# A change to a kernel

A Trainium2 kernel in raw Bass. Each change is traced through the code before it is run; then its result is given, and at the end why.

## The inputs

From the reference program:

~~~python
kernel_name = 'mk_prb_d1_jaxref_r4_9ba0bd'
~~~

The reference program's inputs, by name, type and shape:

~~~text
L0_attn_hidden_states: float32 [1, 2048, 512]
L0_attn_Wq: float32 [512, 384]
L0_attn_Wk: float32 [512, 384]
L0_attn_Wv: float32 [512, 768]
L0_attn_Wa: float32 [512, 6]
L0_attn_Wb: float32 [512, 6]
L0_attn_Wg: float32 [512, 768]
L0_attn_Wo: float32 [768, 512]
L0_attn_conv_wq: float32 [384, 4]
L0_attn_conv_wk: float32 [384, 4]
L0_attn_conv_wv: float32 [768, 4]
L0_attn_A_log: float32 [6]
L0_attn_dt_bias: float32 [6]
L0_attn_norm_weight: float32 [128]
L0_ffn_gate_cp: float32 [8134]
L0_ffn_up_cp: float32 [8134]
L0_ffn_down_cp: float32 [8134]
~~~

## The kernel

This version passes the check below. Parts that the changes do not touch are left out, as marked.

~~~python
import concourse.bass as bass
from concourse import mybir
from contextlib import ExitStack
import numpy as np
F32 = mybir.dt.float32
F16 = mybir.dt.float16
BF16 = mybir.dt.bfloat16
U8 = mybir.dt.uint8
ALU = mybir.AluOpType
ACT = mybir.ActivationFunctionType
T_ALL, D = 2048, 512
HB = D // 128
ST = 512
NST = T_ALL // ST
CH = 128
NCH = ST // CH
NH, DK, DV = 6, 64, 128
NPAIR = NH // 2
KD, VD = NH * DK, NH * DV
TAPS = 4
NQK = 2 * KD // 128
NV = VD // 128
# ... lines 23 to 29 left out
W_SCALE = 64.0
# ... lines 31 to 41 left out
NSTG = 4
KQ_HEADS = ((0, 2), (1, 3), (4,), (5,))
def spline_shapes():
# ... lines 45 to 47 left out
    first = i.reshape(NCOL, 128)[:, 0]
# ... lines 49 to 53 left out
    hi = powers.astype(np.float16)
    lo = (powers - hi).astype(np.float16)
# ... lines 56 to 62 left out
def group_shapes(knot, start, powers, step):
# ... lines 64 to 84 left out
    hi = basis.astype(np.float16)
    own = kn[member].transpose(1, 0, 2).reshape(128, NG, 1)
    before = (own > sample.reshape(1, NG, NW)).reshape(128, NG * NW)
# ... lines 88 to 94 left out
    def val(self, per, n):
        assert self.first() or self.off * per + n > 0
        return self.off * per + n if self.reg is None else self.reg * per + (self.off * per + n)
    def idx(self):
        return self.off if self.reg is None else self.reg + self.off
    def first(self):
        return self.reg is None and self.off == 0
# ... lines 102 to 106 left out
        self.at, self.n = at, 0
# ... lines 108 to 145 left out
    for bank, u in order:
# ... lines 147 to 203 left out
class PoolCubics:
# ... lines 205 to 211 left out
        self.half, self.one = P.phalf[:, 0:1].unsqueeze(1).unsqueeze(1).broadcast_to(shape), P.ones[:, 0:NCR]
# ... lines 213 to 216 left out
    def slopes(self, pool):
# ... lines 218 to 221 left out
        link(pool, tt(out=self.frac[:, 1, :], in0=self.frac[:, 0, :], in1=self.one, op=ALU.subtract))
        link(pool, tt(out=t1, in0=p1, in1=p2, op=ALU.subtract))
        link(pool, tt(out=t2, in0=p3, in1=p0, op=ALU.subtract))
# ... lines 225 to 228 left out
        link(pool, tt(out=t2, in0=p2, in1=p0, op=ALU.subtract))
# ... lines 230 to 233 left out
        link(pool, tt(out=t1, in0=p0, in1=t1, op=ALU.subtract))
# ... lines 235 to 237 left out
        link(pool, tt(out=c2, in0=t1, in1=t2, op=ALU.subtract))
# ... lines 239 to 258 left out
class Preparation:
    def __init__(self, nc, A, scr, P, sb, sem, stage, control, turns, exact, halves, T1):
# ... lines 261 to 263 left out
        self.nw, self.nw_s = sb("nw", [128, 1]), sb("nw_s", [128, 1])
# ... lines 265 to 278 left out
        self.staged = [sem(f"staged{i}") for i in range(NSTG)]
        self.ab_in, self.small_in, self.hi_done, self.lo_done = sem("ab_in"), sem("small_in"), sem("hi_done"), sem("lo_done")
        self.const_made, self.padded, self.gathered = sem("const_made"), sem("padded"), sem("gathered")
# ... lines 282 to 288 stand in the diff
    def parts(self, i):
        P = self.P
        if i < len(self.pieces):
            col = self.pieces[i][2]
            return (self.stage[i % NSTG].rearrange("p (b n) -> p b n", b=HB),
                    P.w_hi[:, :, col:col + 384], P.w_lo[:, :, col:col + 384])
        h0 = 3 * (i - len(self.pieces))
        return (self.stage[i % NSTG].rearrange("p (h n) -> p h n", h=3),
                P.wo_hi[:, h0:h0 + 3, :], P.wo_lo[:, h0:h0 + 3, :])
    @staticmethod
    def count(i):
        return i + 1 if i < 2 else i + 2
    def load_piece(self, eng, i):
        if i >= NSTG:
            eng.wait_ge(self.lo_done, self.count(i - NSTG))
        if i < len(self.pieces):
            w, c0, _ = self.pieces[i]
            src = w.rearrange("(b p) n -> p b n", p=128)[:, :, c0:c0 + 384]
        else:
            h0 = 3 * (i - len(self.pieces))
            src = self.A.Wo.rearrange("(h p) n -> p h n", p=128)[:, h0:h0 + 3, :]
        eng.dma_start(self.parts(i)[0], src).then_inc(self.staged[i % NSTG], 16)
# ... lines 311 to 313 left out
    def load_small(self, sp):
# ... lines 315 to 317 left out
        for b in range(NPAIR):
            for which, w in enumerate((A.cwk, A.cwq)):
                sp.dma_start(P.taps[:, NPAIR * which + b, :], w[128 * b:128 * b + 128, :]).then_inc(small_in, 16)
# ... lines 321 to 323 left out
    SMALL = 16 * (2 + 2 * NPAIR + 3)
# ... lines 325 to 332 left out
    def gather_control_points(self, sp, half):
# ... lines 334 to 336 left out
        for c0, c1, j0 in (runs[:middle], runs[middle:])[half]:
            src = bass.AP(tensor=scr.pad.tensor, offset=scr.pad.offset + j0,
                          ap=[[NCP + 3, 3], [1, 5], [1, c1 - c0]])
            sp.dma_start(scr.ctrl[:, :, c0:c1], src, allow_slow_non_contiguous=c1 - c0 == 1).then_inc(self.gathered, 16)
# ... lines 341 to 351 left out
    def decay_weights_high(self, act):
        act.wait_ge(self.ab_in, 32)
        self.nc.scalar.activation(self.P.wab_hi[:], self.ab_stage[:], ACT.Copy, scale=W_SCALE).then_inc(self.hi_done, 1)
    def piece_high(self, act, i):
        act.wait_ge(self.staged[i % NSTG], 16 * (i // NSTG + 1))
        src, hi, _ = self.parts(i)
        if i == len(self.pieces):
            act.wait_ge(self.small_in, self.SMALL)
# ... lines 360 to 365 stand in the diff
        act.wait_ge(self.small_in, self.SMALL)
        self.nc.scalar.activation(P.nega[:], P.nega[:], ACT.Exp).then_inc(self.nega_ready, 1)
        act.wait_ge(self.nega_ready, 1)
        self.nc.scalar.activation(P.nega[:], P.nega[:], ACT.Copy, scale=-1.0).then_inc(self.nega_ready, 1)
    def decay_weights_low(self, dve):
        dve.wait_ge(self.hi_done, 3)
        self.nc.vector.scalar_tensor_tensor(out=self.P.wab_lo[:], in0=self.ab_stage[:], scalar=W_SCALE, in1=self.P.wab_hi[:],
                                            op0=ALU.mult, op1=ALU.subtract).then_inc(self.lo_done, 1)
# ... lines 374 to 382 stand in the diff
        self.cubics.slopes(dve)
        self.cubics.curved(dve)
        self.cubics.shifted(dve)
    def coefficients_high(self, dve):
        self.nc.vector.tensor_scalar(self.dsp[:, 0], self.exact, W_SCALE / 2, None, ALU.mult).then_inc(self.coef_hi, 1)
    def coefficients_low(self, dve):
        dve.wait_ge(self.coef_hi, 1)
        self.nc.vector.scalar_tensor_tensor(out=self.dsp[:, 1], in0=self.exact, scalar=W_SCALE / 2, in1=self.dsp[:, 0],
                                            op0=ALU.mult, op1=ALU.subtract).then_inc(self.coef_lo, 1)
# ... lines 392 to 417 left out
def attend(nc, A, scr, P, zone, start, block, sem, nst=NST):
    uses, per = bank_uses()
    with ExitStack() as ctx:
        def sb(name, shape, dt=F32):
            return ctx.enter_context(nc.sbuf_tensor(name, shape, dt))
# ... lines 423 to 440 left out
        gC = sb("gC", [128, NCH, NPAIR])
# ... lines 442 to 447 left out
        kq = sb("kq", [128, NPAIR, 2, ST])
# ... lines 449 to 468 left out
        bank = [ctx.enter_context(nc.psum_tensor(f"bank{i}", [128, 512], F32)) for i in range(4)]
# ... lines 470 to 478 left out
        dve_step, t32_step = sem("dve_step"), sem("t32_step")
# ... lines 480 to 482 left out
        gm_ready, a_masked = sem("gm_ready"), sem("a_masked")
        taps_ready, tap_step, v_conv = sem("taps_ready"), sem("tap_step"), sem("v_conv")
        diag_ready, t_placed, w_placed = sem("diag_ready"), sem("t_placed"), sem("w_placed")
# ... lines 486 to 489 left out
        prep = Preparation(nc, A, scr, P, sb, sem,
                           [BA[:, 0, NCHH // 2 * i:NCHH // 2 * (i + 1), :].rearrange("p i c -> p (i c)") for i in range(2)]
                           + [V[:, NCH // 2 * i:NCH // 2 * (i + 1), :, :].rearrange("p c h d -> p (c h d)") for i in range(2)],
                           gate[:, NCH - 1, :], og_hi[:].rearrange("p h c -> p (h c)").bitcast(F32),
                           xr[:, 0, :], xr[:, 1, :], T1)
# ... lines 495 to 518 left out
        def _(pe):
# ... lines 520 to 629 left out
            def solve(s):
# ... lines 631 to 634 left out
                parts = [gate_parts(s, NCH - 1, h) for h in range(2)]
                for k in range(NCH + 3):
                    if k in (1, 3):
                        crossed(s, k)
                        next(parts[0])
# ... lines 640 to 659 left out
                    if k in (1, 2):
                        next(parts[0])
                    if k >= 4:
                        next(parts[1])
# ... lines 664 to 690 left out
                    if k == 4:
                        next(parts[1])
                    if k == 5:
                        v_transposes(s, NV - 1)
# ... lines 695 to 703 left out
            def down_weights(s, c):
                following = At(None, s.idx() + 1)
                before = {0: [(("vtr", NV - 1), s), (("gate", NCH - 1, 1), s)], 1: []}
                if c == 1:
                    pe.wait_ge(downs.picked, NCH * s.idx() + 1)
                for u, at in before.get(c, [(("ln", t), following) for t in range(2 * c - 4, 2 * c - 2)] if s.idx() < nst - 1 else []):
                    ready(pe, u, at)
                downs.polynomial(pe, NCH * s.idx() + c, SCRATCH)
            def recur(s, c):
                if c >= 1:
                    ready(pe, ("dS", c - 1), s)
                state_products(s, c, "KS", 0)
# ... lines 716 to 725 stand in the diff
                    ready(pe, ("KS", c, hf), s)
                    for h in range(hf, NH, 2):
                        ins = nc.tensor.matmul(ps[:, 128 * (h // 2):128 * (h // 2) + 128], W[:, ch(c, h), :], Rr[:, h, :], start=True, stop=True)
                    ins.then_inc(f, 1)
                if c >= 2 and s.idx() == nst - 1:
                    pe.wait_ge(downs.picked, NCH * s.idx() + c)
# ... lines 732 to 741 stand in the diff
                    ready(pe, ("U", c, hf), s)
                for h in range(NH):
# ... lines 744 to 747 left out
                pe.wait_ge(a_masked, s.val(NCH, c + 1))
# ... lines 749 to 755 left out
            def transpose_out(s, c):
                pe.wait_ge(og_ready, s.val(NCH, c + 1))
                for hf in range(2):
                    ps, f = claim(("OT", c, hf), s)
                    for h in range(3):
                        ins = nc.tensor.transpose(ps[:, 128 * h:128 * h + 128], O[:, c % 2, 2 * h + hf, :], P.ident[:])
                    ins.then_inc(f, 1)
            def project_out(s, c):
                if c < NCH - 1:
                    ps, f = claim(("WO", c), s)
                else:
                    ps, f = bank[LATE_BANK], late_full
                for hf in range(2):
                    ready(pe, ("OT", c, hf), s)
                for h in range(NH):
                    ins = split_product(ps[:], P.wo_hi[:, h, :], P.wo_lo[:, h, :], og_hi[:, h, :], og_lo[:, h, :], True,
                                        h == 0, h == NH - 1)
                ins.then_inc(f, 1)
            def local(s, blocks, before=None):
                for n in blocks:
                    block_products(s, n)
                if s.first():
                    pe.wait_ge(prep.lo_done, 5)
# ... lines 779 to 792 left out
                if s.first():
                    pe.wait_ge(prep.lo_done, 7)
                for n in range(NV):
# ... lines 796 to 805 left out
                if before is not None:
                    ready(pe, ("KQ", NCH - 1, LATE_BANK - 4), s)
                    project_out(before, NCH - 1)
# ... lines 809 to 813 left out
            pe.wait_ge(prep.lo_done, 1)
            for n in range(NPAIR):
                block_products(s0, n)
            pe.wait_ge(prep.lo_done, 3)
            decay_products(s0)
            local(s0, range(NPAIR, NQK))
            pe.wait_ge(prep.lo_done, 9)
            for r in range(nst - 1):
# ... lines 822 to 835 left out
                project_out(b, NCH - 2)
# ... lines 837 to 862 left out
        def _(dve):
# ... lines 864 to 872 left out
            def ln_moments(s):
                dve.wait_ge(ln_step, s.val(LN_STEPS, NCH))
                def link_ln(ins, n):
                    ins.then_inc(ln_step, 1)
                    dve.wait_ge(ln_step, s.val(LN_STEPS, NCH + n))
                link_ln(v.tensor_tensor(mv[:, :, 0], stats[:, :, 1], stats[:, :, 4], ALU.add), 1)
                link_ln(v.tensor_tensor(ln_d[:], stats[:, :, 1], stats[:, :, 4], ALU.subtract), 2)
                link_ln(v.tensor_tensor(mv[:, :, 1], stats[:, :, 2], stats[:, :, 5], ALU.add), 3)
                link_ln(v.tensor_scalar(mv[:, :, 0], mv[:, :, 0], 0.5, None, ALU.mult), 4)
                link_ln(v.tensor_tensor(ln_d[:], ln_d[:], ln_d[:], ALU.mult), 5)
                link_ln(v.tensor_scalar(mv[:, :, 1], mv[:, :, 1], 1.0 / D, EPS, ALU.mult, ALU.add), 6)
                v.scalar_tensor_tensor(out=mv[:, :, 1], in0=ln_d[:], scalar=0.25, in1=mv[:, :, 1],
                                       op0=ALU.mult, op1=ALU.add).then_inc(ln_stats, 1)
            def ln_apply(s, tiles):
                dve.wait_ge(ln_rstd, s.val(1, 1))
                for t in tiles:
                    v.tensor_scalar(xb[:, t, :], xb[:, t, :], mv[:, t, 0:1], rstd[:, t:t + 1],
                                    ALU.subtract, ALU.mult).then_inc(xn_ready, 1)
            def xn_parts(s, tiles):
                for t in tiles:
# ... lines 893 to 895 left out
                    v.tensor_tensor(x_lo[:, :, cols], ps[:].rearrange("p (b c) -> p b c", b=HB), x_hi[:, :, cols],
                                    ALU.subtract).then_inc(d, 1)
# ... lines 898 to 901 left out
            def decays(s):
# ... lines 903 to 906 left out
                link(v.scalar_tensor_tensor(out=z[:], in0=ab[:, :, 0:NH], scalar=1.0 / W_SCALE,
                                            in1=P.dtb[:].unsqueeze(1).broadcast_to([128, NCH, NH]), op0=ALU.mult, op1=ALU.add))
                link(v.tensor_scalar(nb[:], ab[:, :, NH:2 * NH], -1.0 / W_SCALE, None, ALU.mult))
# ... lines 910 to 917 left out
            def convolve(s, blocks):
                for i in range(TAPS):
                    for n in blocks:
# ... lines 921 to 924 left out
                        src = raw[:, n % 3, i:i + ST]
                        out = cv[:, n % 2, :]
                        w = P.taps[:, n, i:i + 1]
                        if i == 0:
                            ins = v.tensor_scalar(out, src, w, None, ALU.mult)
                        else:
                            dve.wait_ge(dve_step, last[n])
                            ins = v.scalar_tensor_tensor(out=out, in0=src, scalar=w, in1=out, op0=ALU.mult, op1=ALU.add)
# ... lines 933 to 950 left out
            def query_scales(s):
# ... lines 952 to 954 left out
                v.tensor_scalar(eq[:], ps[:, 0:NCHH], DK * EPS / W_SCALE ** 2, None, ALU.mult).then_inc(d, 1)
            def k_tokens(s, c):
                filled(dve, ("ktr", c), s)
                ps, d = out_of(("ktr", c))
# ... lines 959 to 964 stand in the diff
                    u = ("KQ", c, p)
# ... lines 966 to 995 left out
            def invert_blocks(s):
                cleared = s.val(T32_STEPS, 2)
# ... lines 998 to 1002 left out
                done_to = [cleared, cleared]
                tmp = bank[6]
                for j in range(SUB - 1):
# ... lines 1006 to 1020 left out
                    for k, c0, c1, prod in todo:
                        dve.wait_ge(t32_step, done_to[k])
                        rest = tv[:, j + 1:SUB, c0:c1]
                        done_to[k] = step(v.tensor_tensor(rest, rest, prod, ALU.subtract))
# ... lines 1025 to 1036 left out
            def solve(s, before, following):
                dve.wait_ge(v_conv, s.val(NV, NV - 1))
                for k in range(NCH + 3):
# ... lines 1040 to 1045 left out
                    if k == 0 and before is not None:
                        residual(before, NCH - 1)
                    c = k - 1
                    if 0 <= c < NCH:
# ... lines 1050 to 1055 left out
                        for even, odd in zip(EVEN, ODD):
                            ins = v.tensor_scalar(W[even, mine, odd], heads32(ps, even), -1.0, None, ALU.mult)
# ... lines 1058 to 1063 stand in the diff
                        ps, d = out_of(("Z2", c))
                        v.tensor_scalar(W[TOP, NH * c:NH * c + NH, BOTTOM], heads64(ps, TOP), -1.0, None,
# ... lines 1066 to 1070 left out
            def right_sides(s, c):
                if c == 0:
                    ready(dve, ("vtr", NV - 1), s)
# ... lines 1074 to 1082 left out
            def state(s, c):
# ... lines 1084 to 1086 left out
                for b in range(NPAIR):
# ... lines 1088 to 1098 left out
            def mean_squares(s, c):
                dve.wait_ge(ss_ready, s.val(NCH, c + 1))
                v.scalar_tensor_tensor(out=t6[:, c % 2, :], in0=ss[:, c % 2, :], scalar=1.0 / (DV * W_SCALE ** 2),
# ... lines 1102 to 1109 left out
            def og_part(s, c):
                for hf in range(2):
# ... lines 1112 to 1114 left out
                    v.tensor_tensor(og_lo[:, hs, :], heads3(ps), og_hi[:, hs, :], ALU.subtract).then_inc(d, 1)
            def residual(s, c):
# ... lines 1117 to 1123 left out
                v.scalar_tensor_tensor(out=xr[:, c % 2, :], in0=ps[:], scalar=W_SCALE ** -2, in1=xr[:, c % 2, :],
                                       op0=ALU.mult, op1=ALU.add).then_inc(d, 1)
            def local(s, before=None, following=None):
                if before is not None:
# ... lines 1128 to 1133 left out
                token_scales(s)
                for c in range(NCH):
# ... lines 1136 to 1143 stand in the diff
                if s.first():
                    prep.spline_cubics(dve)
                    clear_inversion(s)
                else:
                    last_diagonals(s)
                invert_blocks(s)
# ... lines 1150 to 1164 stand in the diff
                    xn_parts(following, range(2 * c - 4, 2 * c - 2))
                if c >= 1:
# ... lines 1167 to 1172 stand in the diff
                outputs(b, c)
                if c == 1:
                    og_part(b, c - 1)
            def outputs_end(b):
                mean_squares(b, NCH - 1)
                start.feature_lo(dve, s0, 4, bank[0])
# ... lines 1179 to 1184 left out
                start.feature_lo(dve, s0, 5, bank[1])
# ... lines 1186 to 1189 left out
            ln_moments(s0)
            ln_apply(s0, range(NCH))
            prep.piece_low(dve, 0)
            xn_parts(s0, range(NCH))
            prep.piece_low(dve, 1)
            prep.decay_weights_low(dve)
            prep.piece_low(dve, 2)
            prep.piece_low(dve, 3)
# ... lines 1198 to 1200 left out
            convolve(s0, (0, 1))
            decays(s0)
# ... lines 1203 to 1209 stand in the diff
                steps.start(s)
                for c in range(NCH):
# ... lines 1212 to 1221 left out
            for c in range(NCH):
                recur(b, c)
                if c == 2:
                    start.feature_lo(dve, s0, 0, bank[0])
                    start.feature_lo(dve, s0, 1, bank[1])
            outputs_end(b)
        @block.scalar
        def _(act):
            sc = nc.scalar
            def xn_high(s, tiles):
                if not s.first() and tiles[0] == 0:
                    act.wait_ge(spilled, s.val(32, 0))
                for t in tiles:
                    filled(act, ("ln", t), s)
                    ps, _ = out_of(("ln", t))
                    sc.activation(x_hi[:, :, CH * t:CH * t + CH], ps[:].rearrange("p (b c) -> p b c", b=HB),
                                  ACT.Copy).then_inc(xhi_ready, 1)
            def decays(s):
                act.wait_ge(ab_ready, s.val(1, 1))
                sc.activation(e1[:], az[:], ACT.Exp, scale=-1.0).then_inc(ab_exp, 1)
# ... lines 1242 to 1244 left out
            def gates(s, c, h):
# ... lines 1246 to 1252 left out
                sc.activation(gate[:, c, 384 * h:384 * h + 384], ps[:, 0:384], ACT.Silu, scale=1.0 / W_SCALE).then_inc(d, 1)
            def raw_out(s, n):
# ... lines 1255 to 1261 left out
                if not (s.first() and n < 3):
# ... lines 1263 to 1265 left out
                    else:
                        act.wait_ge(v_conv, s.val(NV, (n - 2 if n < 3 else n - NQK - 2)))
                sc.activation(raw[:, n % 3, TAPS - 1:], ps[:], ACT.Copy, scale=1.0 / W_SCALE).then_inc(d, 1)
            def v_taps(s, n):
# ... lines 1270 to 1272 left out
                if i >= 2:
                    act.wait_ge(v_conv, s.val(NV, i - 1))
                sc.activation(cv[:, n % 2, :], raw[:, n % 3, TAPS - 1:], ACT.Copy, scale=P.taps[:, n, TAPS - 1:TAPS]
# ... lines 1276 to 1282 left out
                for t in range(TAPS - 1):
                    sc.activation(tap_products[i % 2][:, t, :], raw[:, n % 3, t:t + ST], ACT.Copy,
                                  scale=P.taps[:, n, t:t + 1]).then_inc(taps_ready, 1)
            def v_tokens(s, n):
                u = ("vtr", n)
                filled(act, u, s)
# ... lines 1289 to 1294 stand in the diff
            def silu(s, n):
                if n < NQK:
                    act.wait_ge(cv_ready, s.val(NQK, n + 1))
                    dst = kq[:, n % NPAIR, n // NPAIR, :]
                else:
                    act.wait_ge(v_conv, s.val(NV, n - NQK + 1))
# ... lines 1301 to 1306 left out
            def square(s, n):
                act.wait_ge(silu_done, s.val(NBLK, n + 1))
                sc.activation(square_of(n), kq[:, n % NPAIR, n // NPAIR, :], ACT.Square).then_inc(sq_ready, 1)
# ... lines 1310 to 1325 left out
            def take_diagonals(s, c):
                if s.first() and c == 0:
                    act.wait_ge(prep.diag_cleared, 1)
# ... lines 1329 to 1331 left out
                for q in range(NSUB):
                    rows = slice(SUB * q, SUB * q + SUB)
                    ins = sc.activation(diag[rows, NH * c:NH * c + NH, :], BA[rows, 0, NH * c:NH * c + NH, rows], ACT.Copy)
                ins.then_inc(diag_ready, 1)
            def place_inverses(s):
                act.wait_ge(t32_step, s.val(T32_STEPS, T32_STEPS - 1))
                for q in range(2):
                    rows = slice(SUB * q, SUB * q + SUB)
                    sc.activation(T1[rows, :, rows], Tc[rows, 0:NCHH, :], ACT.Copy).then_inc(t_placed, 1)
            def local(s, before=None):
                for n in range(NQK):
                    raw_out(s, n)
                    if n == 1 and before is not None:
                        decays(s)
                    if n == 1 and s.first():
                        prep.piece_high(act, NSTG)
                    if n >= 2:
                        silu(s, n - 2)
                    if n == 3 and before is not None:
# ... lines 1351 to 1353 left out
                    if n >= 3:
                        square(s, n - 3)
# ... lines 1356 to 1361 stand in the diff
                    pair_exps(s, c)
                    if c == 0:
                        decay_exps(s)
                    if c == 1:
                        square(s, NQK - 2)
# ... lines 1367 to 1373 stand in the diff
                    take_diagonals(s, NCH - 1)
                for n in range(NV):
                    v_taps(s, NQK + n)
                    if n < NV - 1:
# ... lines 1378 to 1390 left out
                for c in range(NCH):
# ... lines 1392 to 1398 left out
                    sc.activation(X2s[BOTTOM, c % 2, :, :], ps[BOTTOM, 0:64 * NH].rearrange("p (h c) -> p h c", h=NH),
                                  ACT.Copy).then_inc(d, 1)
                v_tokens(s, NV - 1)
                gates(s, NCH - 1, 1)
            def q_state(s, c):
                for hf in range(2):
# ... lines 1405 to 1407 left out
                    for h in range(hf, NH, 2):
                        ins = sc.activation(O[:, c % 2, h, :], ps[:, 128 * (h // 2):128 * (h // 2) + 128], ACT.Copy,
                                            scale=gam[:, ch(c, h):ch(c, h) + 1])
                    ins.then_inc(d, 1)
            def updates(s, c):
                for hf in range(2):
# ... lines 1414 to 1416 left out
                    sc.activation(U[:, hf:NH:2, :], ps[:, 0:HALF].rearrange("p (h d) -> p h d", h=3), ACT.Copy).then_inc(d, 1)
# ... lines 1418 to 1425 left out
            def og_high(s, c):
                for hf in range(2):
                    u = ("OT", c, hf)
                    filled(act, u, s)
                    ps, _ = out_of(u)
                    sc.activation(og_hi[:, hf:NH:2, :], ps[:, 0:HALF].rearrange("p (h c) -> p h c", h=3),
# ... lines 1432 to 1439 stand in the diff
                if c == 1:
                    og_high(b, c - 1)
                squares(b, c)
            def outputs_end(b):
                og_high(b, NCH - 1)
# ... lines 1445 to 1447 left out
            for i in range(NSTG):
                prep.load_piece(act, i)
            prep.piece_high(act, 0)
            act.wait_ge(prep.const_made, CONSTANTS)
            xn_high(s0, range(NCH))
            prep.piece_high(act, 1)
            prep.decay_weights_high(act)
            prep.piece_high(act, 2)
            prep.piece_high(act, 3)
# ... lines 1457 to 1468 left out
            for c in range(NCH):
                if c == NCH - 1:
                    start.feature_hi(act, s0, 2, bank[0])
                    start.feature_hi(act, s0, 3, bank[1])
# ... lines 1473 to 1475 left out
                if c == 2:
                    start.feature_hi(act, s0, 0, bank[0])
                    start.feature_hi(act, s0, 1, bank[1])
            start.feature_hi(act, s0, 4, bank[0])
# ... lines 1480 to 1483 left out
            start.feature_hi(act, s0, 5, bank[1])
        @block.gpsimd
        def _(pool):
# ... lines 1487 to 1503 left out
            def add_taps(s, n):
                i = n - NQK
                tp, c = tap_products[i % 2], cv[:, n % 2, :]
                pool.wait_ge(taps_ready, s.val(TAPS * NV, TAPS * i + 2))
                g_.tensor_tensor(out=c, in0=c, in1=tp[:, 0, :], op=ALU.add).then_inc(tap_step, 1)
                if i < NV - 1:
                    halo(s, n + 1)
                pool.wait_ge(taps_ready, s.val(TAPS * NV, TAPS * i + TAPS))
                g_.tensor_tensor(out=tp[:, 1, :], in0=tp[:, 1, :], in1=tp[:, 2, :], op=ALU.add).then_inc(tap_step, 1)
                pool.wait_ge(tap_step, s.val(2 * NV, 2 * i + 2))
                g_.tensor_tensor(out=c, in0=c, in1=tp[:, 1, :], op=ALU.add).then_inc(v_conv, 1)
# ... lines 1515 to 1521 left out
            def mask_weights(s, c):
                ready(pool, ("KQ", c, len(KQ_HEADS) - 1), s)
                a = BA[:, 1, NH * c:NH * c + NH, :]
                g_.tensor_tensor(out=a, in0=a, in1=P.upto[:].unsqueeze(1).broadcast_to([128, NH, CH]),
                                 op=ALU.mult).then_inc(a_masked, 1)
            def local(s, before=None):
                for n in range(NQK):
                    halo(s, n)
                    if n == 1 and before is not None:
# ... lines 1531 to 1534 left out
                    if n == (NQK - 1 if s.first() else NQK - 2):
                        pool.wait_ge(g_ready, s.val(1, 1))
# ... lines 1537 to 1561 stand in the diff
                for n, q in enumerate((2, 3, 0, 1)):
                    rows = slice(SUB * q, SUB * q + SUB)
# ... lines 1564 to 1569 stand in the diff
            def beside(b, c):
                if c >= 1:
# ... lines 1572 to 1581 left out
            g_.memset(diag[:], 0.0).then_inc(prep.diag_cleared, 1)
            g_.memset(W[:], 0.0).then_inc(prep.cleared, 1)
# ... lines 1584 to 1614 left out
        def _(sp):
            def load_x(s, b):
                sp.wait_ge(v_conv, b.val(NV, NV))
# ... lines 1618 to 1633 left out
            for i in range(NSTG, NSTG + 2):
                prep.load_piece(sp, i)
            prep.gather_control_points(sp, 0)
            for i in range(NSTG + 2, 2 * NSTG):
# ... lines 1638 to 1687 left out
            sp.wait_ge(v_conv, b.val(NV, NV))
# ... lines 1689 to 1727 left out
def feed(nc, A, scr, start, block, sem, nst=NST):
    with ExitStack() as ctx:
        def sb(name, shape, dt=F32):
            return ctx.enter_context(nc.sbuf_tensor(name, shape, dt))
        pf = [ctx.enter_context(nc.psum_tensor(f"pf{i}", [128, 512], F32)) for i in range(2)]
# ... lines 1733 to 1741 left out
        it = sb("it", [128, 2, IB, ST], F16)
# ... lines 1743 to 1751 left out
        def ahead(s):
# ... lines 1753 to 1755 left out
        def _(sp):
# ... lines 1757 to 1759 left out
            def moves(s, parts):
                for n in parts:
# ... lines 1762 to 1786 left out
        def _(pool):
# ... lines 1788 to 1792 left out
            def gather(out, g, src, arrived):
                pool.indirect_dma_start(out, None, src, bass.IndirectOffsetOnAxis(ap=start.member[:, g:g + 1], axis=0)
# ... lines 1795 to 1808 left out
        def _(pe):
# ... lines 1810 to 1842 left out
            def groups(s, before, following):
                for i in range(IB):
                    gate_up(s, i, 0)
                    gate_up(s, i, 1)
                    if before is not None and i < len(PIECES) - EARLY:
                        down(before, *PIECES[EARLY + i])
                    elif before is not None:
                        down(s, *PIECES[EARLY + i - len(PIECES)])
                    elif i in OPEN_SLOTS:
                        down(s, *PIECES[OPEN_SLOTS.index(i)])
# ... lines 1853 to 1860 stand in the diff
                groups(*neighbours(s))
            for t, j in PIECES[EARLY:]:
                down(At(None, nst - 1), t, j)
        @block.scalar
        def _(act):
            sc = nc.scalar
            def gated(s, i):
# ... lines 1868 to 1870 left out
                sc.activation(sg[:, i % 2, :], pg[i % 2][:], ACT.Silu, scale=1.0 / W_SCALE).then_inc(sg_ready, 1)
            def inter_hi(s, i):
                act.wait_ge(h_ready, s.val(IB, i + 1))
                sc.activation(its[s.idx() % 2][:, 0, i, :], hh[:, i % 2, :], ACT.Copy).then_inc(hi_ready, 1)
            def groups(s, following):
                for i in range(IB):
# ... lines 1877 to 1884 stand in the diff
                inter_hi(s, IB - 1)
            for s in range(nst):
                groups(At(None, s), At(None, s + 1) if s < nst - 1 else None)
        @block.vector
        def _(dve):
# ... lines 1890 to 1896 left out
            def inter_lo(s, i):
                dve.wait_ge(hi_ready, s.val(IB, i + 1))
                inner = its[s.idx() % 2]
                v.tensor_tensor(inner[:, 1, i, :], hh[:, i % 2, :], inner[:, 0, i, :], ALU.subtract).then_inc(it_ready, 1)
            def finish(s, t):
                dve.wait_ge(down_made, s.val(NCH, t + 1))
                dve.wait_ge(y_in[t % 2], s.val(16 * NCH // 2, 16 * (t // 2 + 1)))
                v.scalar_tensor_tensor(out=yr[:, t % 2, :], in0=pd[t % 2][:], scalar=W_SCALE ** -2, in1=yr[:, t % 2, :],
                                       op0=ALU.mult, op1=ALU.add).then_inc(down_read, 1)
            def groups(s, before, following):
                if s.idx() == 1:
                    dve.wait_ge(start.down_stored, 32 * nst)
                for i in range(IB):
                    if before is not None and i in FINISHES:
                        finish(before, FINISHES.index(i))
                    product(s, i)
                    if i >= 1:
                        inter_lo(s, i - 1)
# ... lines 1915 to 1922 stand in the diff
            for t in range(NCH):
                finish(At(None, nst - 1), t)
# ... lines 1925 to 1954 left out
        self.before = masks[:, 0:NG * NW].rearrange("p (c e) -> p c e", e=NW)
# ... lines 1956 to 2021 left out
        first = sum(self.BATCHES[:c])
# ... lines 2023 to 2038 left out
class Downs:
# ... lines 2040 to 2071 left out
    def first(self, act, n, banks):
        act.wait_ge(self.poly_made, n + 1)
        if n >= 2:
            act.wait_ge(self.w_made, n - 1)
        self.nc.scalar.activation(self.wt[:, n % 2, :], banks[0][:], ACT.Copy).then_inc(self.first_copied, 1)
# ... lines 2077 to 2084 left out
    def high(self, act, n):
# ... lines 2086 to 2088 left out
        self.nc.scalar.activation(self.block(0, n), self.by_block(n), ACT.Copy).then_inc(self.w_hi_made, 1)
    def low(self, pool, n):
        pool.wait_ge(self.w_hi_made, n + 1)
        self.nc.gpsimd.tensor_tensor(out=self.block(1, n), in0=self.by_block(n), in1=self.block(0, n),
                                     op=ALU.subtract).then_inc(self.w_made, 1)
# ... lines 2094 to 2098 left out
class Opening:
# ... lines 2100 to 2106 left out
        at = 0
# ... lines 2108 to 2126 left out
    def load_basis(self, sp):
        for functions, src in ((self.b_hi, self.A.basis_hi), (self.b_lo, self.A.basis_lo)):
            sp.dma_start(functions.rearrange("p k b f -> p (k b f)"), src).then_inc(self.basis_in, 16)
# ... lines 2130 to 2132 left out
        for part, src in enumerate((self.scr.xh, self.scr.xl)):
# ... lines 2134 to 2146 left out
    def features(self, pe, s, n, ps):
        g, b = n // HB, n % HB
        if n == 0:
            pe.wait_ge(self.x_in[s.idx() % 2], 32 * (s.idx() // 2 + 1))
        if s.first() and n == 0:
            pe.wait_ge(self.basis_in, 32)
        if not (s.first() and n < 2):
            pe.wait_ge(self.feat_lo, s.val(NP, n - 1))
        mm, x_hi, x_lo = self.nc.tensor.matmul, self.x[s.idx() % 2][:, 0, b, :], self.x[s.idx() % 2][:, 1, b, :]
        mm(ps[:], self.b_hi[:, g, b, :], x_hi, start=True, stop=False)
        mm(ps[:], self.b_hi[:, g, b, :], x_lo, start=False, stop=False)
        mm(ps[:], self.b_lo[:, g, b, :], x_hi, start=False, stop=True).then_inc(self.feat_made, 1)
    def feature_hi(self, act, s, n, ps):
        act.wait_ge(self.feat_made, s.val(NP, n + 1))
        if not (s.first() and n < self.MOVES):
            act.wait_ge(self.moved[n % self.MOVES], s.val(32 * NG8, 32 * (n // self.MOVES)))
        self.nc.scalar.activation(self.f_hi[:, n % self.MOVES, :], ps[:], ACT.Copy, scale=1.0 / W_SCALE).then_inc(self.feat_hi, 1)
    def feature_lo(self, dve, s, n, ps):
        dve.wait_ge(self.feat_hi, s.val(NP, n + 1))
        self.nc.vector.scalar_tensor_tensor(out=self.f_lo[:, n % self.MOVES, :], in0=ps[:], scalar=1.0 / W_SCALE,
                                            in1=self.f_hi[:, n % self.MOVES, :], op0=ALU.mult, op1=ALU.subtract
                                            ).then_inc(self.feat_lo, 1)
# ... lines 2169 to 2179 left out
    def turned_high(self, act, n, ps):
        act.wait_ge(self.turned_made, n + 1)
        for e, (own, other) in enumerate(self.HALVES):
            self.nc.scalar.activation(self.turned(self.c_hi, n, e, own), self.turned_from(ps, e), ACT.Copy,
                                      scale=W_SCALE).then_inc(self.turned_hi, 1)
    def turned_low(self, dve, n, ps):
        v = self.nc.vector
        for e, (own, other) in enumerate(self.HALVES):
            dve.wait_ge(self.turned_hi, 2 * n + e + 1)
            v.scalar_tensor_tensor(out=self.turned(self.c_lo, n, e, own), in0=self.turned_from(ps, e), scalar=W_SCALE,
                                   in1=self.turned(self.c_hi, n, e, own), op0=ALU.mult, op1=ALU.subtract).then_inc(self.turned_lo, 1)
# ... lines 2191 to 2207 left out
        self.ident, self.ones, self.after, self.upto = (sb(n, [128, 128]) for n in ("ident", "ones", "after", "upto"))
        self.pair = sb("pair", [128, 2])
        self.mhalf, self.phalf = sb("mhalf", [128, NCH * NH]), sb("phalf", [128, NCH * NH])
        self.S, self.halo, self.zeros = (
            sb("S", [128, NPAIR, DV]), sb("halo", [128, NBLK, TAPS - 1]), sb("zeros", [128, TAPS - 1]))
def build(nc, A, nst=NST):
# ... lines 2214 to 2216 left out
    with ExitStack() as outer:
        def shared(name, shape, dt=F32):
            return outer.enter_context(nc.sbuf_tensor(name, shape, dt))
        def sem(name):
            return outer.enter_context(nc.semaphore(name))
# ... lines 2222 to 2224 left out
        with ExitStack() as ctx:
            def sb(name, shape, dt=F32):
                return ctx.enter_context(nc.sbuf_tensor(name, shape, dt))
# ... lines 2228 to 2248 left out
~~~

## The check

Each version is built for the chip and then run in the instruction-level simulator with its race detector on. The run must end, and the outputs must be finite and agree with the reference within bounds. A version can fail by a data race, a semaphore race, a deadlock, NaN or inf, wrong values, a read of memory that it has not written, or a refusal by the build. The simulator fills memory that was never written with NaN and refuses most reads of bytes that still belong to an earlier tile.

## Change 1, to the kernel above

~~~diff
--- before.py
+++ after.py
@@ -282,7 +282,7 @@
         self.ctrl_in, self.coef_out = sem("ctrl_in"), sem("coef_out")
         self.nw_ready, self.nega_ready, self.coef_hi, self.coef_lo = (
             sem("nw_ready"), sem("nega_ready"), sem("coef_hi"), sem("coef_lo"))
-        self.cleared, self.diag_cleared = sem("cleared"), sem("diag_cleared")
+        self.cleared, self.diag_cleared, self.scaled = sem("cleared"), sem("diag_cleared"), sem("scaled")
         self.pieces = [(A.Wk, 0, 0), (A.Wq, 0, KD)]
         self.pieces += [(A.Wg, 384 * i, 2 * KD + VD + 384 * i) for i in range(2)]
         self.pieces += [(A.Wv, 384 * i, 2 * KD + 384 * i) for i in range(2)]
@@ -360,6 +360,10 @@
             self.nc.scalar.activation(self.nw_s[:], self.nw[:], ACT.Copy, scale=W_SCALE).then_inc(self.nw_ready, 1)
             act.wait_ge(self.nw_ready, 1)
         scale = W_SCALE if i < len(self.pieces) else self.nw_s[:]
+        if i >= NSTG:
+            self.nc.scalar.activation(src, src, ACT.Copy, scale=scale).then_inc(self.scaled, 1)
+            act.wait_ge(self.scaled, i - NSTG + 1)
+            scale = 1.0
         self.nc.scalar.activation(hi, src, ACT.Copy, scale=scale).then_inc(self.hi_done, 1)
     def decay_rates(self, act):
         P = self.P
@@ -374,9 +378,13 @@
     def piece_low(self, dve, i):
         dve.wait_ge(self.hi_done, self.count(i))
         src, hi, lo = self.parts(i)
-        scale = W_SCALE if i < len(self.pieces) else self.nw_s[:]
-        self.nc.vector.scalar_tensor_tensor(out=lo, in0=src, scalar=scale, in1=hi,
+        self.nc.vector.scalar_tensor_tensor(out=lo, in0=src, scalar=W_SCALE, in1=hi,
                                             op0=ALU.mult, op1=ALU.subtract).then_inc(self.lo_done, 1)
+    def scaled_low(self, pool, i):
+        pool.wait_ge(self.hi_done, self.count(i))
+        pool.wait_ge(self.lo_done, self.count(i) - 1)
+        src, hi, lo = self.parts(i)
+        self.nc.gpsimd.tensor_tensor(out=lo, in0=src, in1=hi, op=ALU.subtract).then_inc(self.lo_done, 1)
     def spline_cubics(self, dve):
         dve.wait_ge(self.small_in, self.SMALL)
         dve.wait_ge(self.ctrl_in, 16)
@@ -716,10 +724,10 @@
                 if c < 2:
                     state_products(s, c, "QS", 1)
                 else:
+                    project_out(s, c - 2)
                     if c == NCH - 1 and s.idx() == nst - 1:
                         start.features(pe, s0, 2, bank[0])
                         start.features(pe, s0, 3, bank[1])
-                    project_out(s, c - 2)
                 ready(pe, ("Z2", c), s)
                 for hf in range(2):
                     ps, f = claim(("U", c, hf), s)
@@ -732,10 +740,12 @@
                 if c == 2 and s.idx() == nst - 1:
                     pe.wait_ge(start.turned_lo, 2)
                 if c == NCH - 1 and s.idx() == nst - 1:
+                    transpose_out(s, c - 1)
                     pe.wait_ge(start.feat_lo, 4)
                 down_weights(s, c)
                 if c >= 2:
-                    transpose_out(s, c - 1)
+                    if not (c == NCH - 1 and s.idx() == nst - 1):
+                        transpose_out(s, c - 1)
                     state_products(s, c, "QS", 1)
                 ps, f = claim(("dS", c), s)
                 for hf in range(2):
@@ -959,6 +969,8 @@
                 v.tensor_tensor(ktok[:, c, :].rearrange("p (h k) -> p h k", h=NH), ps[:, 0:KD].rearrange("p (h k) -> p h k", h=NH),
                                 ks[:, NH * c:NH * c + NH].unsqueeze(2).broadcast_to([128, NH, DK]), ALU.mult).then_inc(d, 1)
             def scores(s, c):
+                if s.first() and c % 2 == 0:
+                    dve.wait_ge(prep.lo_done, prep.count(NSTG + c // 2))
                 for hf in range(2):
                     ready(dve, ("D", c, hf), s)
                 for p, heads in enumerate(KQ_HEADS):
@@ -1058,6 +1070,8 @@
                         ins.then_inc(d, 1)
                     if following is not None and k in STATS_IN:
                         ln_tile_stats(following, STATS_IN[k])
+                        if k == NCH + 2:
+                            ln_moments(following)
                     c = k - 3
                     if 0 <= c < NCH:
                         filled(dve, ("Z2", c), s)
@@ -1136,8 +1150,6 @@
                     scores(s, c)
                     if c == 0:
                         key_scales(s)
-                    if s.first() and c < NSTG - 1:
-                        prep.piece_low(dve, NSTG + 1 + c)
                     if c < NCH // 2:
                         k_tokens(s, 2 * c)
                         k_tokens(s, 2 * c + 1)
@@ -1150,15 +1162,10 @@
                 solve(s, before, following)
             def recur(b, c, following=None):
                 right_sides(b, c)
-                if following is not None and c == 0:
-                    ln_moments(following)
                 if c >= 1:
                     mean_squares(b, c - 1)
                 if b.idx() == nst - 1 and c == 2:
                     start.turned_low(dve, 0, bank[0])
-                if b.idx() == nst - 1 and c == NCH - 1:
-                    start.feature_lo(dve, s0, 2, bank[0])
-                    start.feature_lo(dve, s0, 3, bank[1])
                 if following is not None and c in (1, 2):
                     ln_apply(following, range(2 * c - 2, 2 * c))
                 if following is not None and c >= 2:
@@ -1167,6 +1174,10 @@
                     gated(b, c - 1)
                 if c >= 2:
                     residual(b, c - 2)
+                if b.idx() == nst - 1 and c == NCH - 1:
+                    start.feature_lo(dve, s0, 2, bank[0])
+                    start.feature_lo(dve, s0, 3, bank[1])
+                if c >= 2:
                     og_part(b, c - 1)
                 downs.pick(dve, NCH * b.idx() + c, SCRATCH)
                 state(b, c)
@@ -1203,7 +1214,6 @@
             convolve(s0, (2, 3))
             decays_end(s0)
             convolve(s0, (4, 5))
-            prep.piece_low(dve, NSTG)
             local(s0, None, At(None, 1))
             for r in range(nst - 1):
                 s, b = At(None, r + 1), At(None, r)
@@ -1289,6 +1299,8 @@
                 ps, d = out_of(u)
                 if n == 0:
                     act.wait_ge(nk_ready, s.val(1, 1))
+                if n == 0 and s.first():
+                    act.wait_ge(prep.lo_done, prep.count(2 * NSTG - 1))
                 for c in range(NCH):
                     ins = sc.activation(V[:, c, n, :], ps[:, 128 * c:128 * c + 128], ACT.Copy, scale=nk[:, ch(c, n):ch(c, n) + 1])
                 ins.then_inc(d, 1)
@@ -1356,6 +1368,8 @@
                 gates(s, 0, 0)
                 square(s, NQK - 3)
                 gates(s, 0, 1)
+                if s.first():
+                    prep.piece_high(act, NSTG + 1)
                 silu(s, NQK - 2)
                 silu(s, NQK - 1)
                 for c in range(NCH):
@@ -1367,7 +1381,7 @@
                         square(s, NQK - 1)
                     if c >= 1:
                         take_diagonals(s, c - 1)
-                    if s.first() and c < NSTG - 1:
+                    if s.first() and 1 <= c < NSTG - 1:
                         prep.piece_high(act, NSTG + 1 + c)
                 raw_out(s, NQK)
                 if s.first():
@@ -1432,8 +1446,11 @@
                                   ACT.Copy).then_inc(oghi_ready, 1)
             def recur(b, c):
                 updates(b, c)
+                ahead = c == NCH - 1 and b.idx() == nst - 1
+                if ahead:
+                    og_high(b, c - 1)
                 downs.first(act, NCH * b.idx() + c, SCRATCH)
-                if c >= 2:
+                if c >= 2 and not ahead:
                     og_high(b, c - 1)
                 q_state(b, c)
                 downs.high(act, NCH * b.idx() + c)
@@ -1537,25 +1554,35 @@
                         masked_g(s, 0)
                     if n == 2 and s.idx() == 1:
                         samples.gather(pool, range(12, 13))
+                    if n == NPAIR and s.first():
+                        prep.scaled_low(pool, NSTG)
                 masked_g(s, 1)
                 if s.idx() == 1:
                     samples.gather(pool, range(13, 14))
                 for c in range(2, NCH):
                     masked_g(s, c)
+                    if s.first() and c == 2:
+                        prep.scaled_low(pool, NSTG + 1)
                     if s.idx() == 1:
                         samples.gather(pool, range(12 + c, 13 + c))
                 ready(pool, ("sums",), s)
                 g_.tensor_tensor(out=nk[:], in0=sums[:, 3 * NCHH:4 * NCHH], in1=P.phalf[:, 0:NCHH],
                                  op=ALU.pow).then_inc(nk_ready, 1)
-                for c in range(NCH - 1):
-                    mask_weights(s, c)
+                if s.first():
+                    for i in range(NSTG + 2, 2 * NSTG):
+                        prep.scaled_low(pool, i)
+                else:
+                    for c in range(NCH - 1):
+                        mask_weights(s, c)
                 halo(s, NQK)
                 for n in range(NQK, NBLK):
                     add_taps(s, n)
-                mask_weights(s, NCH - 1)
                 if s.first():
                     pool.wait_ge(prep.cleared, 1)
-                pool.wait_ge(a_masked, s.val(NCH, NCH))
+                    pool.wait_ge(v_conv, NV)
+                else:
+                    mask_weights(s, NCH - 1)
+                    pool.wait_ge(a_masked, s.val(NCH, NCH))
                 if s.idx() == 1:
                     samples.landed(pool, range(12, IB))
                 pool.wait_ge(t32_step, s.val(T32_STEPS, T32_STEPS))
@@ -1564,6 +1591,8 @@
                     g_.tensor_copy(W[rows, :, rows], Wc[rows, 0:NCHH, :]).then_inc(w_placed, 1)
                     pool.wait_ge(w_placed, s.val(NSUB, n + 1))
                 if s.first():
+                    for c in range(NCH):
+                        mask_weights(s, c)
                     pool.wait_ge(samples.ctrl_in, 48)
                     samples.cubics.slopes(pool)
                     samples.cubics.shifted(pool)
@@ -1853,8 +1882,8 @@
                     n = i + ahead(s)
                     if HB <= n + HB < NP:
                         start.features(pe, s, HB + n, pf[n % 2])
-                    if following is not None and 6 <= n < 6 + HB:
-                        start.features(pe, following, n - 6, pf[n % 2])
+                    if following is not None and 6 <= i < 6 + HB:
+                        start.features(pe, following, i - 6, pf[i % 2])
             def neighbours(s):
                 return At(None, s), At(None, s - 1) if s >= 1 else None, At(None, s + 1) if s < nst - 1 else None
             for s in range(nst):
@@ -1877,8 +1906,8 @@
                     n = i - 1 + ahead(s)
                     if i >= 1 and n < HB:
                         start.feature_hi(act, s, HB + n, pf[n % 2])
-                    if following is not None and 6 <= n < 6 + HB:
-                        start.feature_hi(act, following, n - 6, pf[n % 2])
+                    if following is not None and 6 <= i - 1 < 6 + HB:
+                        start.feature_hi(act, following, i - 7, pf[(i - 1) % 2])
                     gated(s, i)
                     if i >= 1:
                         inter_hi(s, i - 1)
@@ -1915,8 +1944,8 @@
                     n = i - 1 + ahead(s)
                     if i >= 1 and n < HB:
                         start.feature_lo(dve, s, HB + n, pf[n % 2])
-                    if following is not None and 6 <= n < 6 + HB:
-                        start.feature_lo(dve, following, n - 6, pf[n % 2])
+                    if following is not None and 6 <= i - 1 < 6 + HB:
+                        start.feature_lo(dve, following, i - 7, pf[(i - 1) % 2])
                 inter_lo(s, IB - 1)
             for s in range(nst):
                 groups(At(None, s), At(None, s - 1) if s >= 1 else None, At(None, s + 1) if s < nst - 1 else None)
~~~

### Trace

1. Inventory, in diff order.
 - New semaphore `scaled`.
 - `piece_high` for i >= 4 scales the stage in place, waits on `scaled`, then writes hi with scale 1.0.
 - `piece_low` keeps W_SCALE only. New `scaled_low` on Pool subtracts and increments `lo_done`.
 - PE: `project_out(s, c - 2)` goes ahead of features 2 and 3. In the last recur, `transpose_out` goes ahead of `feat_lo` 4.
 - DVE: `scores` waits on `lo_done`; `ln_moments` moves into `solve`; `piece_low` 4 to 7 are removed; `feature_lo` 2 and 3 move after `residual`.
 - Act: `v_tokens` waits on `lo_done`; `piece_high(5)` comes earlier; `og_high` comes earlier in the last recur.
 - Pool: `scaled_low` 4 to 7 are added, and the first step's `mask_weights` move after the W copies.
 - feed: the following step's features are indexed by i.

2. Counts on `hi_done` and `lo_done`. `count` gives 1, 2 for pieces 0, 1 and 4, 5 for pieces 2, 3; the decay weights take 3. Pieces 4 to 7 take 6, 7, 8, 9. Can two engines' increments on `lo_done` mix? DVE posts 1 to 5. Pool posts 6 only after `pool.wait_ge(self.lo_done, self.count(i) - 1)`, which is 5, and 7, 8, 9 each wait for the one before. Every value therefore has one possible increment. PE's waits at 5, 7, 9 and the loads' waits at 1, 2, 4, 5 keep their meaning.

3. In-place scaling. Act waits on `staged[i % NSTG]` at 32 for i = 4 to 7, writes src, and increments `scaled` to 1, 2, 3, 4. It waits for `i - NSTG + 1`, which is the same number, before reading src for hi. Pool reads src after `hi_done`. Is the value unchanged? Then hi = round(64·w) and lo = 64·w − hi; for pieces 6 and 7 the factor is `nw_s`, ready through `nw_ready` at i == 6. DVE formerly multiplied inside its own instruction, with the same single fp32 product. The operands of `tensor_tensor` are all SBUF, so Pool's lack of PSUM access, which the Trainium skill's PSUM page states, does not matter. Shapes [128,4,384] and [128,3,512] agree on all three operands.

4. Stage reuse. Stages 0 and 1 are the two halves of `BA[:, 0]`; 2 and 3 are the halves of V. `scores` for c = 0 waits for count(4) = 6, and for c = 2 waits for count(5) = 7. Chunks 0 and 1 lie in half 0, chunks 2 and 3 in half 1, so each half is released before its overwrite. V is written by `v_tokens`; n = 0 waits for count(7) = 9, and later n follow on Act. Both WAR pairs are ordered.

5. Can those waits form a cycle? Pool reaches `scaled_low(4)` at n = 3; it needs `hi_done` 6, which Act posts at its n = 1. So `scores(0)` is fed. `scaled_low(5)` follows `masked_g(s, 2)` and needs `hi_done` 7, posted before Act's chunk loop. `masked_g`'s own waits are left out, but 0 and 1 run ahead of the loop, so the plausible need of 2 is D(0).
 PE waits for `lo_done` 7 before the V blocks. In the passing code that 7 came from `piece_low(5)` after `scores(0)` on DVE, which itself waits on D(0), so D(0) precedes that PE wait. No cycle appears.

6. Pieces 6 and 7. Pool runs them after `nk_ready`, needing `hi_done` 8 and 9 from Act at c = 1 and c = 2, before `raw_out(s, NQK)`. Act at c = 2 needs D(2), hence `masked_g(2)`, already issued, and `take_diagonals(1)`, hence `scores(1)`, which waits for no new value. `square(s, NQK - 1)` runs at c = 1, ahead of `piece_high(6)`. Act's `v_tokens` comes later. All are reachable, and PE's wait for 9 after `local` follows.

7. `mask_weights` in the first step. The printed waits on `a_masked` are PE's `s.val(NCH, c + 1)` in `recur` and Pool's own. The Pool wait is skipped for the first step and replaced by `v_conv` at NV. W copies read Wc and write W, gated by `cleared` and `t32_step`; neither name is BA. The masks then increment 1 to 4 in order, before `samples.cubics`, and PE still waits for each. The W copies wait on nothing from the masks. Later steps keep the old sequence.

8. The last recur, c = 3. PE: KS, `project_out(1)`, features 2 and 3, U, `transpose_out(2)`, wait for `feat_lo` 4, polynomial.
 - `project_out(1)` needs OT(1), transposed at c = 2, with `og_high(1)` and `og_part(1)` at c = 2 too.
 - Act runs `feature_hi` 2 and 3 before `recur(3)`, then updates(3), `og_high(2)`, `downs.first`. DVE: `right_sides(3)`, `mean_squares(2)`, `gated(2)`, `residual(1)`, `feature_lo` 2 and 3, `og_part(2)`.
 - `gated(2)` gives `og_ready` without `feat_lo`; `residual(1)` needs `project_out(1)`, now ahead of features. `feature_lo` needs nothing after PE's features.
 - `downs.first` needs the polynomial, but `og_high(2)` ahead of it needs only OT(2), issued before the polynomial. The chain advances.

9. WAR on `og_hi`: does `og_high(2)` overwrite what `project_out(1)` reads? It waits on `filled` for OT(2), which PE issues after `project_out(1)`. The Trainium skill's TensorE page says matmuls start and complete in program order, so the read is over. As for banks, the moved work crosses only unclaimed users of bank[0], bank[1] and SCRATCH. In the old order WO(1) followed features in the same recur while `feat_lo` was still pending, so sharing would already have clashed. The claim order itself is unchanged.

10. `ln_moments`. It now runs at k = 6, under `k in STATS_IN`; that table is left out, so whether 6 is a key is not printed. It waits for all NCH statistics, so 6 must hold the last tile; the nested test fits that. `solve(s, .., s+1)` precedes `recur(s, c, s+1)`, so the same step is served once and `ln_apply` at c = 1 follows. The earlier `ln_apply` reads of `mv` ran a step before, on the same queue with many waits between.

11. feed. For steps with `ahead` 0 nothing changes. In the first step, feature k is now at PE i = 6 + k with `pf[i % 2]`, and Act and DVE use i = 7 + k with `pf[(i - 1) % 2]`: k = 0 gives pf[0] on all three, k = 3 gives pf[1]. Feature 0 of the following step waits for `feat_lo` NP − 1, so pf[0] is drained. i reaches 10, within IB since `range(12, IB)` is used.

12. Weighing. No fault is found in the printed lines. The riskiest new access is Act's overwrite of the V stage after Pool's reads, closed by `act.wait_ge(prep.lo_done, prep.count(2 * NSTG - 1))`. What remains open is STATS_IN and `masked_g`'s left-out waits, where a deadlock would be the way to fail. The forecast is that the version passes.

Verdict before the run: it passes the check (chance of passing: 85 in 100).

### Result

The version passed the check. It also gave the right result on a Trainium2 chip.

## Why change 1 passed

A near version failed with a data race:

~~~text
RaceCondition: Serialization hazard (Pool instruction with Q7 core 4 reading SBUF partitions 64-79 then Pool instruction with Q7 core 0 reading SBUF partitions 64-79): the earlier instruction is Pool instruction #77 and engine Pool is only synchronized with Pool instructions through #76 when the current instruction issues; two Q7 cores both reading, or both writing, the same 16 SBUF partitions at the same time can corrupt data and hang the Pool engine (seen on trn2 hardware). Make the Pool engine wait for the earlier instruction's completion before it issues the current one.
Earlier instruction:
[cut]
~~~

From that version to this one:

~~~diff
--- before.py
+++ after.py
@@ -1580,4 +1580,5 @@
                 if s.first():
                     pool.wait_ge(prep.cleared, 1)
+                    pool.wait_ge(v_conv, NV)
                 else:
                     mask_weights(s, NCH - 1)
~~~

The riskiest place is the Pool passage from the last `add_taps` to the first copy `g_.tensor_copy(W[rows, :, rows], Wc[rows, 0:NCHH, :])`. The taps are added over all partitions. The copies go through `(2, 3, 0, 1)`, so the first starts, likely, at partition 64, where Q7 core 0 serves what core 4 served before.

The deciding rule comes from the message: two Pool cores must not both read the same 16 partitions at once, even with no byte shared. The GPSIMD page of the Trainium skill adds that consecutive Pool instructions are no barrier between cores.

In the kernel before the change, `mask_weights(s, NCH - 1)` and `pool.wait_ge(a_masked, s.val(NCH, NCH))` stood in between; that wait covered the tap adds. The change moves the first step's masks after the copies, which removes this cover. `pool.wait_ge(v_conv, NV)` replaces it: the last add itself raises `v_conv` to 6.

The near version lacks only that line. Its message fits: Pool instruction #77 is likely the final add, and #76 the add before it, already covered by `pool.wait_ge(tap_step, s.val(2 * NV, 2 * i + 2))`. Each copy is followed by a wait on `w_placed`, so the masks start behind a completed copy.

The trace in hindsight. The forecast was right. Recounting gives `count` 6, 7, 8, 9 for pieces 4 to 7, `scaled` 1 to 4, and `lo_done` posted in one order. Step 7 came closest: it noted that the Pool wait was "replaced by `v_conv` at NV" but tested only the data of W, Wc and BA, never which Q7 cores read partitions 64-79. Step 12 named the V stage as the riskiest access, not this one. Steps 5 and 10 leaned on left-out waits and on `STATS_IN`; step 11 relied on the unprinted body of `ahead`. The pass settles the open doubt of a deadlock there for this check.

To carry over. When Pool work is moved away from between two Pool instructions whose operands start at different partitions, check that a wait on the earlier one's completion remains, even where they share no data.
